# A change to a kernel

A Trainium2 kernel in raw Bass. Each change is traced through the code before it is run; then its result is given, and at the end why.

## The inputs

From the reference program:

~~~python
kernel_name = 'mk_adj_resnorm_d1_adj_r2_044b35'
_drawn_inputs = setup_inputs
def setup_inputs(seed: int=0):
    np.random.seed(seed)
    _w = jnp.asarray
    def _rec_inputs():
        import jax
        import jax.numpy as jnp
        _gk = jax.random.key(seed)
        x = -0.0005207 + 1.001 * jax.random.normal(jax.random.fold_in(_gk, 1), (4096, 128), jnp.float32)
        _a = jax.random.bernoulli(jax.random.fold_in(_gk, 2), 0.00390625, (4096, 4096))
        adj = _a.astype(jnp.int32)
        return (x, adj)
    x, adj = _rec_inputs()
    def _L0_gnn_setup():
        import jax, jax.numpy as jnp
        import numpy as np
        N = 4096
        IN_F = 128
        OUT_F = 128
        ALPHA = 0.2
        NEG_INF = -1000000000000.0
        def _xavier(key, shape, gain=1.414):
            fan_in, fan_out = (shape[0], shape[1])
            bound = gain * np.sqrt(6.0 / (fan_in + fan_out))
            return jax.random.uniform(key, shape, jnp.float32, -bound, bound)
        key = jax.random.key(seed)
        k1, k2, k3, k4 = jax.random.split(key, 4)
        inp = jax.random.normal(k1, (N, IN_F), jnp.float32)
        adj = jax.random.randint(k2, (N, N), 0, 2, jnp.int32)
        W = _xavier(k3, (IN_F, OUT_F))
        a = _xavier(k4, (2 * OUT_F, 1))
        return {'inp': inp, 'adj': adj, 'W': W, 'a': a}
    _L0_gnn_all = _L0_gnn_setup()
    _L0_gnn_in = {k: v for k, v in _L0_gnn_all.items() if k in ('W', 'a')}
    del _L0_gnn_all
    return {'x': x, 'adj': adj, 'L0_gnn_W': _L0_gnn_in['W'], 'L0_gnn_a': _L0_gnn_in['a']}
def setup_inputs(seed=0):
    import zlib
    import numpy as np
    out = dict(_drawn_inputs(seed))
    spreads = {}
    factors = {}
    for name, (base, spread) in spreads.items():
        noise = np.random.default_rng([zlib.crc32(name.encode()), seed]).standard_normal(out[name].shape)
        drawn = base * np.exp(spread * noise) if base else spread * noise
        out[name] = jnp.asarray(drawn.astype(out[name].dtype))
    for name, factor in factors.items():
        out[name] = (out[name] * factor).astype(out[name].dtype)
    return out
~~~

## The kernel

This version passes the check below.

~~~python
from contextlib import ExitStack
import numpy as np
import concourse.bass as bass
from concourse import mybir
F32 = mybir.dt.float32
BF16 = mybir.dt.bfloat16
I32 = mybir.dt.int32
ALU = mybir.AluOpType
ACT = mybir.ActivationFunctionType
AX = mybir.AxisListType
P = 128
N = 4096
TILES = 8
ROWS = TILES * P
CHUNKS = N // ROWS
STEPS = N // P
PAIR = 2
UNITS = STEPS // PAIR
ADJ_RING = 4
BODY = ADJ_RING
TURNS = UNITS // BODY
MASK_RING = 2
P_RING = 4
YW = P + 1
YS = 132
BANK = 512
SLOT = 256
ALPHA = 0.2
LIFT = 60.0
CUT = float(np.exp(np.float64(LIFT + 1.0)))
STEEP = 1.0e6
EPS = 1e-5
def gat_layer(nc, x_rows, x_cols, w_rows, w_cols, a_cols, identity, adj, out):
    with ExitStack() as ctx:
        def sb(name, shape, dt=F32):
            return ctx.enter_context(nc.sbuf_tensor(name, shape, dt))
        def sem(name):
            return ctx.enter_context(nc.semaphore(name))
        xT = sb("xT", [P, N])
        w_ext = sb("w_ext", [P, YW])
        wT = sb("wT", [P, P])
        a_sb = sb("a_sb", [P, 2])
        ident = sb("ident", [P, P])
        ones_row = sb("ones_row", [1, P])
        ones_sq = sb("ones_sq", [P, P])
        wa = sb("wa", [P, 2])
        wa1_wide = sb("wa1_wide", [P, P])
        x_sum = sb("x_sum", [P, 1])
        x_sum_wide = sb("x_sum_wide", [P, P])
        s2 = sb("s2", [P, STEPS])
        part_max = sb("part_max", [P, 1])
        top_one = sb("top_one", [1, 1])
        q_bias = sb("q_bias", [P, 1])
        f_bias = sb("f_bias", [P, 1])
        q = sb("q", [P, STEPS])
        f = sb("f", [P, STEPS])
        r = sb("r", [P, N])
        h_sum = sb("h_sum", [P, P])
        y = sb("y", [P, STEPS * YS])
        adj_ring = sb("adj_ring", [P, ADJ_RING, PAIR, ROWS], I32)
        mask_ring = sb("mask_ring", [P, MASK_RING, PAIR, ROWS], BF16)
        p_ring = sb("p_ring", [P, P_RING, ROWS])
        x_sb = sb("x_sb", [P, 2, ROWS])
        empty = sb("empty", [P, TILES])
        total = sb("total", [P, TILES])
        scale = sb("scale", [P, TILES])
        num = sb("num", [P, ROWS])
        exp_h = sb("exp_h", [P, ROWS])
        relu_h = sb("relu_h", [P, ROWS])
        elu_h = sb("elu_h", [P, ROWS])
        resid = sb("resid", [P, ROWS])
        stats = sb("stats", [P, TILES, 6])
        moments = sb("moments", [P, TILES, 2])
        eps_col = sb("eps_col", [P, 1])
        sigm_bias = sb("sigm_bias", [P, 1])
        std = sb("std", [P, TILES])
        rstd = sb("rstd", [P, TILES])
        res = sb("res", [P, 2, ROWS])
        ps = ctx.enter_context(nc.psum_tensor("ps", [P, 8 * BANK], F32))
        def acc(chunk):
            half = (chunk % 2) * 4 * BANK
            return ps[:, half:half + 4 * BANK].rearrange("p (n c) -> p n c", c=SLOT)
        y3 = y[:, :].rearrange("p (t c) -> p t c", c=YS)
        SPARE = 4 * BANK + YW + 3
        wa_ps = ps[:, SPARE:SPARE + 2]
        s2_ps = ps[:, SPARE + SLOT:SPARE + SLOT + STEPS]
        max_ps = ps[0:1, 0:P]
        top_ps = ps[:, BANK:BANK + 1]
        hsum_ps = ps[:, 2 * BANK:2 * BANK + P]
        w_landed = sem("w_landed")
        xT_landed = [sem(f"xT_landed{c}") for c in range(CHUNKS)]
        adj_landed = [sem(f"adj_landed{s}") for s in range(ADJ_RING)]
        x_landed = [sem("x_landed0"), sem("x_landed1")]
        stored = [sem("stored0"), sem("stored1")]
        consts_set = sem("consts_set")
        wa_summed = sem("wa_summed")
        wa_copied = sem("wa_copied")
        wa_spread = sem("wa_spread")
        xsum_done = sem("xsum_done")
        xsum_spread = sem("xsum_spread")
        s2_summed = sem("s2_summed")
        s2_copied = sem("s2_copied")
        part_max_done = sem("part_max_done")
        max_turned = sem("max_turned")
        top_found = sem("top_found")
        top_spread = sem("top_spread")
        bias_ready = sem("bias_ready")
        qf_ready = sem("qf_ready")
        s1_summed = sem("s1_summed")
        r_raw = sem("r_raw")
        r_ready = sem("r_ready")
        hsum_summed = sem("hsum_summed")
        hsum_copied = sem("hsum_copied")
        h_summed = sem("h_summed")
        y_ready = sem("y_ready")
        mask_ready = sem("mask_ready")
        p_ready = sem("p_ready")
        p_used = sem("p_used")
        empty_found = sem("empty_found")
        total_done = sem("total_done")
        scale_ready = sem("scale_ready")
        num_ready = sem("num_ready")
        exp_ready = sem("exp_ready")
        relu_ready = sem("relu_ready")
        elu_ready = sem("elu_ready")
        resid_ready = sem("resid_ready")
        stats_ready = sem("stats_ready")
        moments_ready = sem("moments_ready")
        std_ready = sem("std_ready")
        rstd_ready = sem("rstd_ready")
        res_ready = sem("res_ready")
        block = ctx.enter_context(nc.Block())
        @block.sync
        def _(sp):
            sp.dma_start(wT[:], w_cols).then_inc(w_landed, 16)
            sp.dma_start(a_sb[:], a_cols).then_inc(w_landed, 16)
            sp.dma_start(w_ext[:, 0:P], w_rows).then_inc(w_landed, 16)
            sp.dma_start(ident[:], identity).then_inc(w_landed, 16)
            for c in range(CHUNKS):
                sp.dma_start(xT[:, c * ROWS:(c + 1) * ROWS], x_cols[:, c * ROWS:(c + 1) * ROWS]).then_inc(xT_landed[c], 16)
            for s in range(ADJ_RING):
                sp.dma_start(adj_ring[:, s], adj[s]).then_inc(adj_landed[s], 16)
            with sp.Fori(1, CHUNKS * TURNS) as turn:
                for s in range(BODY):
                    sp.wait_ge(mask_ready, turn * BODY + (s - ADJ_RING + 1))
                    sp.dma_start(adj_ring[:, s], adj[bass.ds(turn * BODY + s, 1)].rearrange("u p k i -> p (u k) i")
                                 ).then_inc(adj_landed[s], 16)
        @block.gpsimd
        def _(pool):
            for c in range(2):
                pool.dma_start(x_sb[:, c], x_rows[c]).then_inc(x_landed[c], 16)
            for c in range(CHUNKS):
                pool.wait_ge(elu_ready, c + 1)
                pool.wait_ge(x_landed[c % 2], 16 * (c // 2 + 1))
                if c >= 1:
                    pool.wait_ge(res_ready, c)
                nc.gpsimd.tensor_tensor(resid[:], elu_h[:], x_sb[:, c % 2], ALU.add).then_inc(resid_ready, 1)
                if c + 2 < CHUNKS:
                    pool.wait_ge(resid_ready, c + 1)
                    pool.dma_start(x_sb[:, c % 2], x_rows[c + 2]).then_inc(x_landed[c % 2], 16)
                pool.wait_ge(res_ready, c + 1)
                pool.dma_start(out[c], res[:, c % 2]).then_inc(stored[c % 2], 16)
            for s in range(2):
                pool.wait_ge(stored[s], 16 * (CHUNKS // 2))
        @block.scalar
        def _(act):
            act.wait_ge(consts_set, 1)
            act.wait_ge(s2_copied, 1)
            act.wait_ge(bias_ready, 2)
            nc.scalar.activation(q[:], s2[:], ACT.Exp, bias=q_bias[:], scale=1.0 - ALPHA).then_inc(qf_ready, 1)
            nc.scalar.activation(f[:], s2[:], ACT.Exp, bias=f_bias[:], scale=ALPHA).then_inc(qf_ready, 1)
            for c in range(CHUNKS):
                act.wait_ge(s1_summed, c + 1)
                nc.scalar.activation(r[:, c * ROWS:(c + 1) * ROWS], ps[:, (c % 2) * 2 * BANK:(c % 2 + 1) * 2 * BANK], ACT.Exp,
                                     bias=q_bias[:], scale=-(1.0 - ALPHA)).then_inc(r_raw, 1)
            def mask(unit, s, landed):
                act.wait_ge(adj_landed[s], landed)
                nc.scalar.activation(mask_ring[:, s % MASK_RING], adj_ring[:, s], ACT.Sigmoid,
                                     bias=sigm_bias[:], scale=STEEP).then_inc(mask_ready, 1)
            def elu_parts(c):
                act.wait_ge(scale_ready, c + 1)
                act.wait_ge(num_ready, c + 1)
                if c >= 1:
                    act.wait_ge(elu_ready, c)
                for n in range(TILES):
                    cols = slice(n * P, (n + 1) * P)
                    e = nc.scalar.activation(exp_h[:, cols], num[:, cols], ACT.Exp, scale=scale[:, n:n + 1])
                e.then_inc(exp_ready, 1)
                for n in range(TILES):
                    cols = slice(n * P, (n + 1) * P)
                    e = nc.scalar.activation(relu_h[:, cols], num[:, cols], ACT.Relu, scale=scale[:, n:n + 1])
                e.then_inc(relu_ready, 1)
            def deviation(c):
                act.wait_ge(moments_ready, c + 1)
                nc.scalar.activation(std[:], moments[:, :, 1], ACT.Sqrt, bias=eps_col[:]).then_inc(std_ready, 1)
            for c in range(CHUNKS):
                for s in range(BODY):
                    unit = c * UNITS + s
                    if unit >= MASK_RING:
                        act.wait_ge(p_ready, PAIR * (unit - MASK_RING + 1))
                    mask(unit, s, 16 * (c * TURNS + 1))
                    if c >= 1 and s == 0:
                        elu_parts(c - 1)
                    if c >= 1 and s == 2:
                        deviation(c - 1)
                with act.Fori(c * TURNS + 1, (c + 1) * TURNS) as turn:
                    for s in range(BODY):
                        act.wait_ge(p_ready, turn * (PAIR * BODY) + PAIR * (s - MASK_RING + 1))
                        mask(None, s, turn * 16 + 16)
            elu_parts(CHUNKS - 1)
            deviation(CHUNKS - 1)
        @block.vector
        def _(dve):
            nc.vector.memset(ones_row[:], 1.0)
            nc.vector.memset(ones_sq[:], 1.0)
            nc.vector.memset(sigm_bias[:], -0.5 * STEEP)
            nc.vector.memset(eps_col[:], EPS).then_inc(consts_set, 1)
            dve.wait_ge(wa_summed, 1)
            nc.vector.tensor_copy(wa[:], wa_ps).then_inc(wa_copied, 1)
            dve.wait_ge(wa_copied, 1)
            dve.wait_ge(consts_set, 1)
            nc.vector.tensor_scalar(wa1_wide[:], ones_sq[:], wa[:, 0:1], None, ALU.mult).then_inc(wa_spread, 1)
            dve.wait_ge(w_landed, 64)
            nc.vector.tensor_copy(w_ext[:, P:YW], wa[:, 1:2]).then_inc(wa_spread, 1)
            for c in range(CHUNKS):
                dve.wait_ge(xT_landed[c], 16)
            nc.vector.reduce_sum(x_sum[:], xT[:], AX.X).then_inc(xsum_done, 1)
            dve.wait_ge(xsum_done, 1)
            nc.vector.tensor_scalar(x_sum_wide[:], ones_sq[:], x_sum[:, 0:1], None, ALU.mult).then_inc(xsum_spread, 1)
            dve.wait_ge(s2_summed, 1)
            nc.vector.reduce_max(part_max[:], s2_ps, AX.X).then_inc(part_max_done, 1)
            nc.vector.tensor_copy(s2[:], s2_ps).then_inc(s2_copied, 1)
            dve.wait_ge(max_turned, 1)
            nc.vector.reduce_max(top_one[:], max_ps, AX.X).then_inc(top_found, 1)
            dve.wait_ge(top_spread, 1)
            nc.vector.tensor_scalar(q_bias[:], top_ps, -(1.0 - ALPHA), LIFT, ALU.mult, ALU.add).then_inc(bias_ready, 1)
            nc.vector.tensor_scalar(f_bias[:], top_ps, -ALPHA, None, ALU.mult).then_inc(bias_ready, 1)
            dve.wait_ge(hsum_summed, 1)
            nc.vector.tensor_copy(h_sum[:], hsum_ps).then_inc(hsum_copied, 1)
            def cut_r(c):
                cols = r[:, c * ROWS:(c + 1) * ROWS]
                dve.wait_ge(r_raw, c + 1)
                nc.vector.tensor_scalar(cols, cols, CUT, None, ALU.min).then_inc(r_ready, 1)
            def make_y(c):
                t = slice(c * TILES, (c + 1) * TILES)
                dve.wait_ge(h_summed, c + 1)
                dve.wait_ge(qf_ready, 2)
                nc.vector.tensor_tensor(y3[:, t, 0:P], acc(1)[:, :, 0:P],
                                        f[:, t].unsqueeze(2).broadcast_to([P, TILES, P]), ALU.mult).then_inc(y_ready, 1)
                nc.vector.tensor_copy(y3[:, t, P], f[:, t]).then_inc(y_ready, 1)
            cut_r(0)
            make_y(0)
            def weigh(rows, k, q_col):
                slot = k % P_RING
                m = mask_ring[:, (k // PAIR) % MASK_RING, k % PAIR]
                nc.vector.scalar_tensor_tensor(p_ring[:, slot], rows, q_col, m, ALU.max, ALU.mult).then_inc(p_ready, 1)
            def totals(c):
                a = acc(c)
                dve.wait_ge(p_used, (c + 1) * STEPS)
                nc.vector.tensor_scalar(empty[:], a[:, :, P], 0.0, None, ALU.is_equal).then_inc(empty_found, 1)
                dve.wait_ge(empty_found, c + 1)
                nc.vector.scalar_tensor_tensor(total[:], empty[:], float(N), a[:, :, P], ALU.mult, ALU.add).then_inc(total_done, 1)
                dve.wait_ge(total_done, c + 1)
                nc.vector.reciprocal(scale[:], total[:]).then_inc(scale_ready, 1)
                dve.wait_ge(hsum_copied, 1)
                if c >= 1:
                    dve.wait_ge(relu_ready, c)
                for n in range(TILES):
                    u = nc.vector.scalar_tensor_tensor(num[:, n * P:(n + 1) * P], h_sum[:], empty[:, n:n + 1], a[:, n, 0:P],
                                                       ALU.mult, ALU.add)
                u.then_inc(num_ready, 1)
            def elu(c):
                dve.wait_ge(exp_ready, c + 1)
                dve.wait_ge(relu_ready, c + 1)
                if c >= 1:
                    dve.wait_ge(resid_ready, c)
                nc.vector.scalar_tensor_tensor(elu_h[:], exp_h[:], 1.0, relu_h[:], ALU.min, ALU.add).then_inc(elu_ready, 1)
            def row_moments(c):
                dve.wait_ge(resid_ready, c + 1)
                for n in range(TILES):
                    u = nc.vector.bn_stats(stats[:, n], resid[:, n * P:(n + 1) * P])
                u.then_inc(stats_ready, 1)
                dve.wait_ge(stats_ready, c + 1)
                for n in range(TILES):
                    u = nc.vector.bn_aggr(moments[:, n], stats[:, n])
                u.then_inc(moments_ready, 1)
            def normalise(c):
                dve.wait_ge(std_ready, c + 1)
                nc.vector.reciprocal(rstd[:], std[:]).then_inc(rstd_ready, 1)
                dve.wait_ge(rstd_ready, c + 1)
                if c >= 2:
                    dve.wait_ge(stored[c % 2], 16 * (c // 2))
                for n in range(TILES):
                    cols = slice(n * P, (n + 1) * P)
                    u = nc.vector.tensor_scalar(res[:, c % 2, cols], resid[:, cols], moments[:, n, 0:1], rstd[:, n:n + 1],
                                                ALU.subtract, ALU.mult)
                u.then_inc(res_ready, 1)
            for c in range(CHUNKS):
                rows = r[:, c * ROWS:(c + 1) * ROWS]
                dve.wait_ge(r_ready, c + 1)
                for k in range(PAIR * BODY):
                    step = c * STEPS + k
                    if k % PAIR == 0:
                        dve.wait_ge(mask_ready, step // PAIR + 1)
                    if step >= P_RING:
                        dve.wait_ge(p_used, step - P_RING + 1)
                    weigh(rows, k, q[:, k:k + 1])
                    if c == 0 and k in (1, 3, 5):
                        make_y((k + 1) // 2)
                        cut_r((k + 1) // 2)
                    if c >= 1 and k == 0:
                        totals(c - 1)
                    if c >= 1 and k == 3:
                        elu(c - 1)
                    if c >= 1 and k == 4:
                        row_moments(c - 1)
                    if c >= 1 and k == 7:
                        normalise(c - 1)
                with dve.Fori(1, TURNS) as turn:
                    for k in range(PAIR * BODY):
                        if k % PAIR == 0:
                            dve.wait_ge(mask_ready, turn * BODY + (c * UNITS + k // PAIR + 1))
                        dve.wait_ge(p_used, turn * (PAIR * BODY) + (c * STEPS + k - P_RING + 1))
                        weigh(rows, k, q[:, bass.ds(turn * (PAIR * BODY) + k, 1)])
            c = CHUNKS - 1
            totals(c)
            elu(c)
            row_moments(c)
            normalise(c)
        @block.tensor
        def _(pe):
            pe.wait_ge(w_landed, 64)
            nc.tensor.matmul(wa_ps, wT[:], a_sb[:], start=True, stop=True).then_inc(wa_summed, 1)
            pe.wait_ge(wa_copied, 1)
            for t in range(STEPS):
                if t % TILES == 0:
                    pe.wait_ge(xT_landed[t // TILES], 16)
                m = nc.tensor.matmul(s2_ps[:, t:t + 1], xT[:, t * P:(t + 1) * P], wa[:, 1:2], start=True, stop=True)
            m.then_inc(s2_summed, 1)
            pe.wait_ge(part_max_done, 1)
            nc.tensor.transpose(max_ps, part_max[:], ident[:]).then_inc(max_turned, 1)
            pe.wait_ge(xsum_spread, 1)
            nc.tensor.matmul(hsum_ps, x_sum_wide[:], w_ext[:, 0:P], start=True, stop=True).then_inc(hsum_summed, 1)
            pe.wait_ge(top_found, 1)
            nc.tensor.matmul(top_ps, ones_row[:], top_one[:], start=True, stop=True).then_inc(top_spread, 1)
            pe.wait_ge(wa_spread, 2)
            def s1_rows(c):
                for half in range(2):
                    cols = slice(c * ROWS + half * BANK, c * ROWS + (half + 1) * BANK)
                    bank = (c % 2) * 2 + half
                    m = nc.tensor.matmul(ps[:, bank * BANK:(bank + 1) * BANK], wa1_wide[:], xT[:, cols], start=True, stop=True)
                m.then_inc(s1_summed, 1)
            def h_tiles(c):
                for n in range(TILES):
                    t = c * TILES + n
                    m = nc.tensor.matmul(acc(1)[:, n, 0:P], xT[:, t * P:(t + 1) * P], w_ext[:, 0:P], start=True, stop=True)
                m.then_inc(h_summed, 1)
            pe.wait_ge(bias_ready, 2)
            pe.wait_ge(s2_copied, 1)
            s1_rows(0)
            h_tiles(0)
            pe.wait_ge(hsum_copied, 1)
            s1_rows(1)
            for c in (2, 3):
                pe.wait_ge(r_raw, c - 1)
                s1_rows(c)
            pe.wait_ge(r_raw, CHUNKS)
            def add_up(c, k, y_tile, first):
                for n in range(TILES):
                    m = nc.tensor.matmul(acc(c)[:, n, 0:YW], p_ring[:, k % P_RING, n * P:(n + 1) * P], y_tile,
                                         start=(first and n % 2 == 0), stop=True, skip_group_check=True)
                m.then_inc(p_used, 1)
            for c in range(CHUNKS):
                if c >= 2:
                    pe.wait_ge(num_ready, c - 1)
                for k in range(PAIR * BODY):
                    if c == 0 and k == 0:
                        pe.wait_ge(y_ready, 2)
                    pe.wait_ge(p_ready, c * STEPS + k + 1)
                    add_up(c, k, y3[:, k, 0:YW], k == 0)
                    if c == 0 and k in (0, 2, 4):
                        pe.wait_ge(y_ready, k + 2)
                        h_tiles(k // 2 + 1)
                if c == 0:
                    pe.wait_ge(y_ready, 2 * CHUNKS)
                with pe.Fori(1, TURNS) as turn:
                    for k in range(PAIR * BODY):
                        pe.wait_ge(p_ready, turn * (PAIR * BODY) + (c * STEPS + k + 1))
                        add_up(c, k, y[:, bass.ds(turn * (PAIR * BODY * YS) + k * YS, YW)], False)
def kernel(x, adj, L0_gnn_W, L0_gnn_a):
    import concourse.bacc as bacc
    from concourse.bass_utils import run_bass_kernel_spmd
    x, adj, W, a = (np.asarray(v) for v in (x, adj, L0_gnn_W, L0_gnn_a))
    v = adj.reshape(CHUNKS, P, TILES, CHUNKS, P, TILES // PAIR, PAIR)
    v = np.ascontiguousarray(v.transpose(0, 3, 5, 4, 6, 2, 1)).reshape(CHUNKS * UNITS, P, PAIR, ROWS)
    arrays = {
        "x_rows": x.reshape(CHUNKS, P, ROWS),
        "x_cols": np.ascontiguousarray(x.reshape(CHUNKS, P, TILES, P).transpose(3, 0, 2, 1)).reshape(P, N),
        "w_rows": W,
        "w_cols": np.ascontiguousarray(W.T),
        "a_cols": np.ascontiguousarray(a.reshape(2, P).T),
        "identity": np.eye(P, dtype=np.float32),
        "adj": v,
    }
    nc = bacc.Bacc("TRN2", target_bir_lowering=False, num_devices=1)
    aps = [nc.dram_tensor(n, list(v.shape), mybir.dt.from_np(v.dtype), kind="ExternalInput").ap() for n, v in arrays.items()]
    out = nc.dram_tensor("out", [CHUNKS, P, ROWS], F32, kind="ExternalOutput").ap()
    gat_layer(nc, *aps, out)
    result = run_bass_kernel_spmd(nc, [arrays], core_ids=[0])
    return result.results[0]["out"].reshape(N, P)
~~~

## The check

Each version is built for the chip and then run in the instruction-level simulator with its race detector on. The run must end, and the outputs must be finite and agree with the reference within bounds. A version can fail by a data race, a semaphore race, a deadlock, NaN or inf, wrong values, a read of memory that it has not written, or a refusal by the build. The simulator fills memory that was never written with NaN and refuses most reads of bytes that still belong to an earlier tile.

## Change 1, to the kernel above

~~~diff
--- before.py
+++ after.py
@@ -19,8 +19,14 @@
 ADJ_RING = 4
 BODY = ADJ_RING
 TURNS = UNITS // BODY
-MASK_RING = 2
-P_RING = 4
+MASK_RING = BODY
+P_RING = PAIR * BODY
+GROUP = 2
+GROUPS = TILES // GROUP
+GROUPED = 4
+H_AT = [0, 3, 5]
+Y_AT = [2, 5, 7]
+TOTALS_AT = 7
 YW = P + 1
 YS = 132
 BANK = 512
@@ -37,7 +43,7 @@
         def sem(name):
             return ctx.enter_context(nc.semaphore(name))
         xT = sb("xT", [P, N])
-        w_ext = sb("w_ext", [P, YW])
+        w_sb = sb("w_sb", [P, P])
         wT = sb("wT", [P, P])
         a_sb = sb("a_sb", [P, 2])
         ident = sb("ident", [P, P])
@@ -45,9 +51,9 @@
         ones_sq = sb("ones_sq", [P, P])
         wa = sb("wa", [P, 2])
         wa1_wide = sb("wa1_wide", [P, P])
-        x_sum = sb("x_sum", [P, 1])
+        halves = sb("halves", [P, N // 2])
+        table_junk = sb("table_junk", [P, 1])
         x_sum_wide = sb("x_sum_wide", [P, P])
-        s2 = sb("s2", [P, STEPS])
         part_max = sb("part_max", [P, 1])
         top_one = sb("top_one", [1, 1])
         q_bias = sb("q_bias", [P, 1])
@@ -80,26 +86,29 @@
         def acc(chunk):
             half = (chunk % 2) * 4 * BANK
             return ps[:, half:half + 4 * BANK].rearrange("p (n c) -> p n c", c=SLOT)
+        def s1_ps(chunk):
+            bank = 4 + 2 * (chunk % 2)
+            return ps[:, bank * BANK:(bank + 2) * BANK]
         y3 = y[:, :].rearrange("p (t c) -> p t c", c=YS)
-        SPARE = 4 * BANK + YW + 3
-        wa_ps = ps[:, SPARE:SPARE + 2]
-        s2_ps = ps[:, SPARE + SLOT:SPARE + SLOT + STEPS]
-        max_ps = ps[0:1, 0:P]
-        top_ps = ps[:, BANK:BANK + 1]
-        hsum_ps = ps[:, 2 * BANK:2 * BANK + P]
+        last_bank = ps[:, 7 * BANK:8 * BANK]
+        s2_ps = last_bank[:, 0:STEPS]
+        wa_ps = last_bank[:, STEPS:STEPS + 2]
+        top_ps = last_bank[:, STEPS + 2:STEPS + 3]
+        max_ps = last_bank[0:1, P:2 * P]
+        hsum_ps = acc(1)[:, 0, P:2 * P]
         w_landed = sem("w_landed")
         xT_landed = [sem(f"xT_landed{c}") for c in range(CHUNKS)]
         adj_landed = [sem(f"adj_landed{s}") for s in range(ADJ_RING)]
         x_landed = [sem("x_landed0"), sem("x_landed1")]
         stored = [sem("stored0"), sem("stored1")]
+        last_stored = sem("last_stored")
         consts_set = sem("consts_set")
         wa_summed = sem("wa_summed")
         wa_copied = sem("wa_copied")
-        wa_spread = sem("wa_spread")
+        wa1_spread = sem("wa1_spread")
         xsum_done = sem("xsum_done")
         xsum_spread = sem("xsum_spread")
         s2_summed = sem("s2_summed")
-        s2_copied = sem("s2_copied")
         part_max_done = sem("part_max_done")
         max_turned = sem("max_turned")
         top_found = sem("top_found")
@@ -113,9 +122,11 @@
         hsum_copied = sem("hsum_copied")
         h_summed = sem("h_summed")
         y_ready = sem("y_ready")
+        first_mask = sem("first_mask")
         mask_ready = sem("mask_ready")
         p_ready = sem("p_ready")
         p_used = sem("p_used")
+        last_sums = sem("last_sums")
         empty_found = sem("empty_found")
         total_done = sem("total_done")
         scale_ready = sem("scale_ready")
@@ -124,18 +135,16 @@
         relu_ready = sem("relu_ready")
         elu_ready = sem("elu_ready")
         resid_ready = sem("resid_ready")
+        last_resid = sem("last_resid")
         stats_ready = sem("stats_ready")
         moments_ready = sem("moments_ready")
         std_ready = sem("std_ready")
         rstd_ready = sem("rstd_ready")
         res_ready = sem("res_ready")
+        last_res_ready = sem("last_res_ready")
         block = ctx.enter_context(nc.Block())
         @block.sync
         def _(sp):
-            sp.dma_start(wT[:], w_cols).then_inc(w_landed, 16)
-            sp.dma_start(a_sb[:], a_cols).then_inc(w_landed, 16)
-            sp.dma_start(w_ext[:, 0:P], w_rows).then_inc(w_landed, 16)
-            sp.dma_start(ident[:], identity).then_inc(w_landed, 16)
             for c in range(CHUNKS):
                 sp.dma_start(xT[:, c * ROWS:(c + 1) * ROWS], x_cols[:, c * ROWS:(c + 1) * ROWS]).then_inc(xT_landed[c], 16)
             for s in range(ADJ_RING):
@@ -145,11 +154,30 @@
                     sp.wait_ge(mask_ready, turn * BODY + (s - ADJ_RING + 1))
                     sp.dma_start(adj_ring[:, s], adj[bass.ds(turn * BODY + s, 1)].rearrange("u p k i -> p (u k) i")
                                  ).then_inc(adj_landed[s], 16)
+            for half in range(2):
+                cols = slice(half * ROWS // 2, (half + 1) * ROWS // 2)
+                sp.wait_ge(last_res_ready, half + 1)
+                sp.dma_start(out[CHUNKS - 1][:, cols], res[:, (CHUNKS - 1) % 2, cols]).then_inc(last_stored, 16)
+            sp.wait_ge(last_stored, 32)
         @block.gpsimd
         def _(pool):
             for c in range(2):
                 pool.dma_start(x_sb[:, c], x_rows[c]).then_inc(x_landed[c], 16)
             for c in range(CHUNKS):
+                pool.wait_ge(xT_landed[c], 16)
+            width = N // 2
+            nc.gpsimd.tensor_tensor(halves[:, 0:width], xT[:, 0:width], xT[:, width:N], ALU.add).then_inc(xsum_done, 1)
+            folds = 1
+            while width > 1:
+                width //= 2
+                pool.wait_ge(xsum_done, folds)
+                nc.gpsimd.tensor_tensor(halves[:, 0:width], halves[:, 0:width], halves[:, width:2 * width], ALU.add
+                                        ).then_inc(xsum_done, 1)
+                folds += 1
+            pool.wait_ge(xsum_done, folds)
+            pool.wait_ge(consts_set, 1)
+            nc.gpsimd.tensor_scalar(x_sum_wide[:], ones_sq[:], halves[:, 0:1], None, ALU.mult).then_inc(xsum_spread, 1)
+            for c in range(CHUNKS - 1):
                 pool.wait_ge(elu_ready, c + 1)
                 pool.wait_ge(x_landed[c % 2], 16 * (c // 2 + 1))
                 if c >= 1:
@@ -160,55 +188,70 @@
                     pool.dma_start(x_sb[:, c % 2], x_rows[c + 2]).then_inc(x_landed[c % 2], 16)
                 pool.wait_ge(res_ready, c + 1)
                 pool.dma_start(out[c], res[:, c % 2]).then_inc(stored[c % 2], 16)
-            for s in range(2):
-                pool.wait_ge(stored[s], 16 * (CHUNKS // 2))
+            pool.wait_ge(stored[0], 32)
+            pool.wait_ge(stored[1], 16)
         @block.scalar
         def _(act):
+            act.dma_start(wT[:], w_cols).then_inc(w_landed, 16)
+            act.dma_start(a_sb[:], a_cols).then_inc(w_landed, 16)
+            act.dma_start(w_sb[:], w_rows).then_inc(w_landed, 16)
+            act.dma_start(ident[:], identity).then_inc(w_landed, 16)
             act.wait_ge(consts_set, 1)
-            act.wait_ge(s2_copied, 1)
+            nc.scalar.activation(table_junk[:], eps_col[:], ACT.Exp)
             act.wait_ge(bias_ready, 2)
-            nc.scalar.activation(q[:], s2[:], ACT.Exp, bias=q_bias[:], scale=1.0 - ALPHA).then_inc(qf_ready, 1)
-            nc.scalar.activation(f[:], s2[:], ACT.Exp, bias=f_bias[:], scale=ALPHA).then_inc(qf_ready, 1)
-            for c in range(CHUNKS):
+            nc.scalar.activation(q[:], s2_ps, ACT.Exp, bias=q_bias[:], scale=1.0 - ALPHA).then_inc(qf_ready, 1)
+            nc.scalar.activation(f[:], s2_ps, ACT.Exp, bias=f_bias[:], scale=ALPHA).then_inc(qf_ready, 1)
+            def make_r(c):
                 act.wait_ge(s1_summed, c + 1)
-                nc.scalar.activation(r[:, c * ROWS:(c + 1) * ROWS], ps[:, (c % 2) * 2 * BANK:(c % 2 + 1) * 2 * BANK], ACT.Exp,
+                nc.scalar.activation(r[:, c * ROWS:(c + 1) * ROWS], s1_ps(c), ACT.Exp,
                                      bias=q_bias[:], scale=-(1.0 - ALPHA)).then_inc(r_raw, 1)
-            def mask(unit, s, landed):
+            make_r(0)
+            make_r(1)
+            def mask(s, landed, count=1):
                 act.wait_ge(adj_landed[s], landed)
-                nc.scalar.activation(mask_ring[:, s % MASK_RING], adj_ring[:, s], ACT.Sigmoid,
-                                     bias=sigm_bias[:], scale=STEEP).then_inc(mask_ready, 1)
-            def elu_parts(c):
-                act.wait_ge(scale_ready, c + 1)
-                act.wait_ge(num_ready, c + 1)
-                if c >= 1:
-                    act.wait_ge(elu_ready, c)
-                for n in range(TILES):
+                nc.scalar.activation(mask_ring[:, s], adj_ring[:, s], ACT.Sigmoid,
+                                     bias=sigm_bias[:], scale=STEEP).then_inc(mask_ready, count)
+            def elu_parts(g, before, tiles):
+                act.wait_ge(scale_ready, g + 1)
+                act.wait_ge(num_ready, g + 1)
+                if before:
+                    act.wait_ge(elu_ready, before)
+                for n in tiles:
                     cols = slice(n * P, (n + 1) * P)
                     e = nc.scalar.activation(exp_h[:, cols], num[:, cols], ACT.Exp, scale=scale[:, n:n + 1])
                 e.then_inc(exp_ready, 1)
-                for n in range(TILES):
+                for n in tiles:
                     cols = slice(n * P, (n + 1) * P)
                     e = nc.scalar.activation(relu_h[:, cols], num[:, cols], ACT.Relu, scale=scale[:, n:n + 1])
                 e.then_inc(relu_ready, 1)
-            def deviation(c):
-                act.wait_ge(moments_ready, c + 1)
+            def deviation(c, groups):
+                act.wait_ge(moments_ready, groups)
                 nc.scalar.activation(std[:], moments[:, :, 1], ACT.Sqrt, bias=eps_col[:]).then_inc(std_ready, 1)
             for c in range(CHUNKS):
                 for s in range(BODY):
                     unit = c * UNITS + s
+                    if unit == 0:
+                        act.wait_ge(first_mask, 1)
+                        continue
                     if unit >= MASK_RING:
                         act.wait_ge(p_ready, PAIR * (unit - MASK_RING + 1))
-                    mask(unit, s, 16 * (c * TURNS + 1))
-                    if c >= 1 and s == 0:
-                        elu_parts(c - 1)
+                    mask(s, 16 * (c * TURNS + 1), 2 if unit == 1 else 1)
                     if c >= 1 and s == 2:
-                        deviation(c - 1)
+                        elu_parts(c - 1, c - 1, range(TILES))
+                    if c >= 1 and s == 3:
+                        deviation(c - 1, c)
                 with act.Fori(c * TURNS + 1, (c + 1) * TURNS) as turn:
                     for s in range(BODY):
                         act.wait_ge(p_ready, turn * (PAIR * BODY) + PAIR * (s - MASK_RING + 1))
-                        mask(None, s, turn * 16 + 16)
-            elu_parts(CHUNKS - 1)
-            deviation(CHUNKS - 1)
+                        mask(s, turn * 16 + 16)
+                if c == 0:
+                    make_r(2)
+                    make_r(3)
+            nc.scalar.activation(table_junk[:], eps_col[:], ACT.Exp)
+            for g in range(GROUPS):
+                elu_parts(CHUNKS - 1 + g, CHUNKS - 1, range(g * GROUP, (g + 1) * GROUP))
+            nc.scalar.activation(table_junk[:], eps_col[:], ACT.Sqrt)
+            deviation(CHUNKS - 1, CHUNKS - 1 + GROUPS)
         @block.vector
         def _(dve):
             nc.vector.memset(ones_row[:], 1.0)
@@ -219,24 +262,16 @@
             nc.vector.tensor_copy(wa[:], wa_ps).then_inc(wa_copied, 1)
             dve.wait_ge(wa_copied, 1)
             dve.wait_ge(consts_set, 1)
-            nc.vector.tensor_scalar(wa1_wide[:], ones_sq[:], wa[:, 0:1], None, ALU.mult).then_inc(wa_spread, 1)
-            dve.wait_ge(w_landed, 64)
-            nc.vector.tensor_copy(w_ext[:, P:YW], wa[:, 1:2]).then_inc(wa_spread, 1)
-            for c in range(CHUNKS):
-                dve.wait_ge(xT_landed[c], 16)
-            nc.vector.reduce_sum(x_sum[:], xT[:], AX.X).then_inc(xsum_done, 1)
-            dve.wait_ge(xsum_done, 1)
-            nc.vector.tensor_scalar(x_sum_wide[:], ones_sq[:], x_sum[:, 0:1], None, ALU.mult).then_inc(xsum_spread, 1)
+            nc.vector.tensor_scalar(wa1_wide[:], ones_sq[:], wa[:, 0:1], None, ALU.mult).then_inc(wa1_spread, 1)
             dve.wait_ge(s2_summed, 1)
             nc.vector.reduce_max(part_max[:], s2_ps, AX.X).then_inc(part_max_done, 1)
-            nc.vector.tensor_copy(s2[:], s2_ps).then_inc(s2_copied, 1)
             dve.wait_ge(max_turned, 1)
             nc.vector.reduce_max(top_one[:], max_ps, AX.X).then_inc(top_found, 1)
             dve.wait_ge(top_spread, 1)
             nc.vector.tensor_scalar(q_bias[:], top_ps, -(1.0 - ALPHA), LIFT, ALU.mult, ALU.add).then_inc(bias_ready, 1)
             nc.vector.tensor_scalar(f_bias[:], top_ps, -ALPHA, None, ALU.mult).then_inc(bias_ready, 1)
-            dve.wait_ge(hsum_summed, 1)
-            nc.vector.tensor_copy(h_sum[:], hsum_ps).then_inc(hsum_copied, 1)
+            dve.wait_ge(adj_landed[0], 16)
+            nc.vector.tensor_scalar(mask_ring[:, 0], adj_ring[:, 0], 0.0, None, ALU.is_gt).then_inc(first_mask, 1)
             def cut_r(c):
                 cols = r[:, c * ROWS:(c + 1) * ROWS]
                 dve.wait_ge(r_raw, c + 1)
@@ -245,88 +280,123 @@
                 t = slice(c * TILES, (c + 1) * TILES)
                 dve.wait_ge(h_summed, c + 1)
                 dve.wait_ge(qf_ready, 2)
-                nc.vector.tensor_tensor(y3[:, t, 0:P], acc(1)[:, :, 0:P],
+                nc.vector.tensor_tensor(y3[:, t, 0:P], acc(min(c, 1))[:, :, 0:P],
                                         f[:, t].unsqueeze(2).broadcast_to([P, TILES, P]), ALU.mult).then_inc(y_ready, 1)
                 nc.vector.tensor_copy(y3[:, t, P], f[:, t]).then_inc(y_ready, 1)
+            make_y(0)
             cut_r(0)
-            make_y(0)
             def weigh(rows, k, q_col):
-                slot = k % P_RING
                 m = mask_ring[:, (k // PAIR) % MASK_RING, k % PAIR]
-                nc.vector.scalar_tensor_tensor(p_ring[:, slot], rows, q_col, m, ALU.max, ALU.mult).then_inc(p_ready, 1)
-            def totals(c):
+                nc.vector.scalar_tensor_tensor(p_ring[:, k % P_RING], rows, q_col, m, ALU.max, ALU.mult).then_inc(p_ready, 1)
+            def totals(c, g, before, tiles):
                 a = acc(c)
-                dve.wait_ge(p_used, (c + 1) * STEPS)
-                nc.vector.tensor_scalar(empty[:], a[:, :, P], 0.0, None, ALU.is_equal).then_inc(empty_found, 1)
-                dve.wait_ge(empty_found, c + 1)
-                nc.vector.scalar_tensor_tensor(total[:], empty[:], float(N), a[:, :, P], ALU.mult, ALU.add).then_inc(total_done, 1)
-                dve.wait_ge(total_done, c + 1)
-                nc.vector.reciprocal(scale[:], total[:]).then_inc(scale_ready, 1)
+                t = slice(tiles[0], tiles[-1] + 1)
+                nc.vector.tensor_scalar(empty[:, t], a[:, t, P], 0.0, None, ALU.is_equal).then_inc(empty_found, 1)
+                dve.wait_ge(empty_found, g + 1)
+                nc.vector.scalar_tensor_tensor(total[:, t], empty[:, t], float(N), a[:, t, P], ALU.mult, ALU.add
+                                               ).then_inc(total_done, 1)
+                dve.wait_ge(total_done, g + 1)
+                nc.vector.reciprocal(scale[:, t], total[:, t]).then_inc(scale_ready, 1)
                 dve.wait_ge(hsum_copied, 1)
-                if c >= 1:
-                    dve.wait_ge(relu_ready, c)
-                for n in range(TILES):
+                if before:
+                    dve.wait_ge(relu_ready, before)
+                for n in tiles:
                     u = nc.vector.scalar_tensor_tensor(num[:, n * P:(n + 1) * P], h_sum[:], empty[:, n:n + 1], a[:, n, 0:P],
                                                        ALU.mult, ALU.add)
                 u.then_inc(num_ready, 1)
-            def elu(c):
-                dve.wait_ge(exp_ready, c + 1)
-                dve.wait_ge(relu_ready, c + 1)
-                if c >= 1:
-                    dve.wait_ge(resid_ready, c)
-                nc.vector.scalar_tensor_tensor(elu_h[:], exp_h[:], 1.0, relu_h[:], ALU.min, ALU.add).then_inc(elu_ready, 1)
-            def row_moments(c):
-                dve.wait_ge(resid_ready, c + 1)
-                for n in range(TILES):
+            def elu(g, before, tiles):
+                cols = slice(tiles[0] * P, (tiles[-1] + 1) * P)
+                dve.wait_ge(exp_ready, g + 1)
+                dve.wait_ge(relu_ready, g + 1)
+                if before:
+                    dve.wait_ge(resid_ready, before)
+                nc.vector.scalar_tensor_tensor(elu_h[:, cols], exp_h[:, cols], 1.0, relu_h[:, cols], ALU.min, ALU.add
+                                               ).then_inc(elu_ready, 1)
+            def row_moments(g, tiles):
+                for n in tiles:
                     u = nc.vector.bn_stats(stats[:, n], resid[:, n * P:(n + 1) * P])
                 u.then_inc(stats_ready, 1)
-                dve.wait_ge(stats_ready, c + 1)
-                for n in range(TILES):
+                dve.wait_ge(stats_ready, g + 1)
+                for n in tiles:
                     u = nc.vector.bn_aggr(moments[:, n], stats[:, n])
                 u.then_inc(moments_ready, 1)
-            def normalise(c):
+            def inverse_deviation(c):
                 dve.wait_ge(std_ready, c + 1)
                 nc.vector.reciprocal(rstd[:], std[:]).then_inc(rstd_ready, 1)
                 dve.wait_ge(rstd_ready, c + 1)
-                if c >= 2:
-                    dve.wait_ge(stored[c % 2], 16 * (c // 2))
-                for n in range(TILES):
+            def normalise(c, tiles):
+                for n in tiles:
                     cols = slice(n * P, (n + 1) * P)
                     u = nc.vector.tensor_scalar(res[:, c % 2, cols], resid[:, cols], moments[:, n, 0:1], rstd[:, n:n + 1],
                                                 ALU.subtract, ALU.mult)
-                u.then_inc(res_ready, 1)
+                return u
             for c in range(CHUNKS):
                 rows = r[:, c * ROWS:(c + 1) * ROWS]
                 dve.wait_ge(r_ready, c + 1)
                 for k in range(PAIR * BODY):
                     step = c * STEPS + k
-                    if k % PAIR == 0:
+                    if step == 0:
+                        dve.wait_ge(first_mask, 1)
+                    elif step % PAIR == 0:
                         dve.wait_ge(mask_ready, step // PAIR + 1)
                     if step >= P_RING:
                         dve.wait_ge(p_used, step - P_RING + 1)
                     weigh(rows, k, q[:, k:k + 1])
-                    if c == 0 and k in (1, 3, 5):
-                        make_y((k + 1) // 2)
-                        cut_r((k + 1) // 2)
-                    if c >= 1 and k == 0:
-                        totals(c - 1)
-                    if c >= 1 and k == 3:
-                        elu(c - 1)
-                    if c >= 1 and k == 4:
-                        row_moments(c - 1)
-                    if c >= 1 and k == 7:
-                        normalise(c - 1)
-                with dve.Fori(1, TURNS) as turn:
+                    if c == 0 and k in Y_AT:
+                        make_y(Y_AT.index(k) + 1)
+                    if c == 0 and k == 7:
+                        dve.wait_ge(hsum_summed, 1)
+                        nc.vector.tensor_copy(h_sum[:], hsum_ps).then_inc(hsum_copied, 1)
+                        cut_r(1)
+                    if c >= 1 and k == TOTALS_AT:
+                        dve.wait_ge(p_used, c * STEPS)
+                        totals(c - 1, c - 1, c - 1, range(TILES))
+                def turn_of_steps(turn, between):
                     for k in range(PAIR * BODY):
                         if k % PAIR == 0:
                             dve.wait_ge(mask_ready, turn * BODY + (c * UNITS + k // PAIR + 1))
                         dve.wait_ge(p_used, turn * (PAIR * BODY) + (c * STEPS + k - P_RING + 1))
                         weigh(rows, k, q[:, bass.ds(turn * (PAIR * BODY) + k, 1)])
+                        if between:
+                            between(k)
+                def last_stages(k):
+                    if k == 1:
+                        elu(c - 1, c - 1, range(TILES))
+                    if k == 4:
+                        dve.wait_ge(resid_ready, c)
+                        row_moments(c - 1, range(TILES))
+                    if k == 6:
+                        inverse_deviation(c - 1)
+                        if c - 1 >= 2:
+                            dve.wait_ge(stored[(c - 1) % 2], 16 * ((c - 1) // 2))
+                        normalise(c - 1, range(TILES)).then_inc(res_ready, 1)
+                if c >= 1:
+                    turn_of_steps(1, last_stages)
+                with dve.Fori(2 if c >= 1 else 1, TURNS) as turn:
+                    turn_of_steps(turn, None)
+                if c == 0:
+                    cut_r(2)
+                    cut_r(3)
             c = CHUNKS - 1
-            totals(c)
-            elu(c)
-            row_moments(c)
-            normalise(c)
+            def last_moments(g):
+                tiles = range(g * GROUP, (g + 1) * GROUP)
+                cols = slice(g * GROUP * P, (g + 1) * GROUP * P)
+                elu(c + g, c, tiles)
+                dve.wait_ge(elu_ready, c + g + 1)
+                nc.vector.tensor_tensor(resid[:, cols], elu_h[:, cols], x_sb[:, c % 2, cols], ALU.add).then_inc(last_resid, 1)
+                dve.wait_ge(last_resid, g + 1)
+                row_moments(c + g, tiles)
+            dve.wait_ge(x_landed[c % 2], 32)
+            for g in range(GROUPS):
+                dve.wait_ge(last_sums, g + 1)
+                totals(c, c + g, c, range(g * GROUP, (g + 1) * GROUP))
+                if g >= 1:
+                    last_moments(g - 1)
+            last_moments(GROUPS - 1)
+            inverse_deviation(c)
+            dve.wait_ge(stored[c % 2], 16)
+            for half in range(2):
+                normalise(c, range(half * TILES // 2, (half + 1) * TILES // 2)).then_inc(last_res_ready, 1)
         @block.tensor
         def _(pe):
             pe.wait_ge(w_landed, 64)
@@ -337,56 +407,72 @@
                     pe.wait_ge(xT_landed[t // TILES], 16)
                 m = nc.tensor.matmul(s2_ps[:, t:t + 1], xT[:, t * P:(t + 1) * P], wa[:, 1:2], start=True, stop=True)
             m.then_inc(s2_summed, 1)
-            pe.wait_ge(part_max_done, 1)
-            nc.tensor.transpose(max_ps, part_max[:], ident[:]).then_inc(max_turned, 1)
-            pe.wait_ge(xsum_spread, 1)
-            nc.tensor.matmul(hsum_ps, x_sum_wide[:], w_ext[:, 0:P], start=True, stop=True).then_inc(hsum_summed, 1)
-            pe.wait_ge(top_found, 1)
-            nc.tensor.matmul(top_ps, ones_row[:], top_one[:], start=True, stop=True).then_inc(top_spread, 1)
-            pe.wait_ge(wa_spread, 2)
             def s1_rows(c):
                 for half in range(2):
                     cols = slice(c * ROWS + half * BANK, c * ROWS + (half + 1) * BANK)
-                    bank = (c % 2) * 2 + half
-                    m = nc.tensor.matmul(ps[:, bank * BANK:(bank + 1) * BANK], wa1_wide[:], xT[:, cols], start=True, stop=True)
+                    m = nc.tensor.matmul(s1_ps(c)[:, half * BANK:(half + 1) * BANK], wa1_wide[:], xT[:, cols],
+                                         start=True, stop=True)
                 m.then_inc(s1_summed, 1)
             def h_tiles(c):
                 for n in range(TILES):
                     t = c * TILES + n
-                    m = nc.tensor.matmul(acc(1)[:, n, 0:P], xT[:, t * P:(t + 1) * P], w_ext[:, 0:P], start=True, stop=True)
+                    m = nc.tensor.matmul(acc(min(c, 1))[:, n, 0:P], xT[:, t * P:(t + 1) * P], w_sb[:],
+                                         start=True, stop=True)
                 m.then_inc(h_summed, 1)
-            pe.wait_ge(bias_ready, 2)
-            pe.wait_ge(s2_copied, 1)
+            pe.wait_ge(part_max_done, 1)
+            nc.tensor.transpose(max_ps, part_max[:], ident[:]).then_inc(max_turned, 1)
+            pe.wait_ge(wa1_spread, 1)
             s1_rows(0)
+            pe.wait_ge(consts_set, 1)
+            pe.wait_ge(top_found, 1)
+            nc.tensor.matmul(top_ps, ones_row[:], top_one[:], start=True, stop=True).then_inc(top_spread, 1)
             h_tiles(0)
-            pe.wait_ge(hsum_copied, 1)
+            pe.wait_ge(qf_ready, 2)
             s1_rows(1)
-            for c in (2, 3):
-                pe.wait_ge(r_raw, c - 1)
-                s1_rows(c)
-            pe.wait_ge(r_raw, CHUNKS)
-            def add_up(c, k, y_tile, first):
-                for n in range(TILES):
+            def add_up(c, k, tiles, y_tile, first):
+                for n in tiles:
                     m = nc.tensor.matmul(acc(c)[:, n, 0:YW], p_ring[:, k % P_RING, n * P:(n + 1) * P], y_tile,
                                          start=(first and n % 2 == 0), stop=True, skip_group_check=True)
-                m.then_inc(p_used, 1)
+                return m
             for c in range(CHUNKS):
+                if c == 1:
+                    pe.wait_ge(r_raw, CHUNKS)
                 if c >= 2:
                     pe.wait_ge(num_ready, c - 1)
                 for k in range(PAIR * BODY):
                     if c == 0 and k == 0:
                         pe.wait_ge(y_ready, 2)
                     pe.wait_ge(p_ready, c * STEPS + k + 1)
-                    add_up(c, k, y3[:, k, 0:YW], k == 0)
-                    if c == 0 and k in (0, 2, 4):
-                        pe.wait_ge(y_ready, k + 2)
-                        h_tiles(k // 2 + 1)
+                    add_up(c, k, range(TILES), y3[:, k, 0:YW], k == 0).then_inc(p_used, 1)
+                    if c == 0 and k in H_AT:
+                        nodes = H_AT.index(k) + 1
+                        pe.wait_ge(r_raw, 2)
+                        pe.wait_ge(y_ready, 2 * nodes)
+                        if nodes == CHUNKS - 1:
+                            pe.wait_ge(xsum_spread, 1)
+                            nc.tensor.matmul(hsum_ps, x_sum_wide[:], w_sb[:], start=True, stop=True
+                                             ).then_inc(hsum_summed, 1)
+                        h_tiles(nodes)
                 if c == 0:
                     pe.wait_ge(y_ready, 2 * CHUNKS)
-                with pe.Fori(1, TURNS) as turn:
+                    pe.wait_ge(hsum_copied, 1)
+                    s1_rows(2)
+                    s1_rows(3)
+                turns = TURNS - 1 if c == CHUNKS - 1 else TURNS
+                with pe.Fori(1, turns) as turn:
                     for k in range(PAIR * BODY):
                         pe.wait_ge(p_ready, turn * (PAIR * BODY) + (c * STEPS + k + 1))
-                        add_up(c, k, y[:, bass.ds(turn * (PAIR * BODY * YS) + k * YS, YW)], False)
+                        add_up(c, k, range(TILES), y[:, bass.ds(turn * (PAIR * BODY * YS) + k * YS, YW)], False
+                               ).then_inc(p_used, 1)
+            c = CHUNKS - 1
+            for k in range(STEPS - PAIR * BODY, STEPS - GROUPED):
+                pe.wait_ge(p_ready, c * STEPS + k + 1)
+                add_up(c, k, range(TILES), y3[:, k, 0:YW], False).then_inc(p_used, 1)
+            pe.wait_ge(p_ready, CHUNKS * STEPS)
+            for g in range(GROUPS):
+                for k in range(STEPS - GROUPED, STEPS):
+                    m = add_up(c, k, range(g * GROUP, (g + 1) * GROUP), y3[:, k, 0:YW], False)
+                m.then_inc(last_sums, 1)
 def kernel(x, adj, L0_gnn_W, L0_gnn_a):
     import concourse.bacc as bacc
     from concourse.bass_utils import run_bass_kernel_spmd
~~~

### Trace

1. The diff, in order.
 - Constants: `MASK_RING` 2→4, `P_RING` 4→8; new `GROUP`, `H_AT`, `Y_AT`, `TOTALS_AT = 7`.
 - Buffers: `w_sb` replaces `w_ext`; `halves` and `table_junk` are new; `x_sum` and `s2` go.
 - PSUM: `s1_ps` takes banks 4-5 or 6-7; s2, wa, top and max move to bank 7; hsum goes to bank 4, columns 128-255.
 - Semaphores: `first_mask`, `last_sums`, `last_resid`, `last_res_ready`, `last_stored`, `wa1_spread`.
 - sync: weight loads leave, the last store arrives.
 - gpsimd: it sums `xT` by folding and serves three chunks.
 - scalar: weight loads, `make_r`, unit 0 skipped, `elu_parts` at s=2, `deviation` at s=3.
 - vector: first mask, `totals` at k=7, later stages inside turn 1, grouped tail.
 - tensor: a new order, h tiles at k=0,3,5, grouped last sums.

2. Space: xT 16, r 16, y 16.5, adj_ring 32, mask_ring 16, p_ring 32, x_sb 8, halves 8, five 4 KiB work buffers 20, res 8: about 172.5 KiB plus a few KiB of small tiles. This is well below the 208 KiB or so that the Trainium skill's SBUF page leaves usable.

3. Does bank 7 collide during setup? `reduce_max(part_max...)` reads s2 after `s2_summed`, and the transpose into bank 7 waits `part_max_done`. `top_ps` is written after `top_found`, so the read of `max_ps` is over. Scalar reads `s2_ps` after `bias_ready` 2, so vector has finished with `top_ps`. `s1_rows(1)`, which overwrites bank 7, waits `qf_ready` 2. Each later `start=True` in bank 7 clears bits and not data, by the Trainium skill's PSUM page, so s2 survives the transpose and the top matmul. Closed.

4. Do h tiles collide with make_y or make_r? `h_tiles(0)` uses banks 0-3, and `add_up(0, 0)` waits `y_ready` 2. `h_tiles(1)` uses banks 4-7 after `r_raw` 2 and `y_ready` 2. Nodes 2 and 3 wait `y_ready` 4 and 6. The hsum matmul precedes `h_tiles(3)`, which writes columns 0-127 and 256-383 of bank 4, leaving 128-255 alone. Vector copies hsum after `make_y(3)`, which waits `h_summed` 4, so tensor has left bank 4; `s1_rows(2)` waits `y_ready` 8 and `hsum_copied`. These waits cover every shared bank here.

5. The gpsimd folds: each waits the preceding `xsum_done` count, the two halves are disjoint, and `x_sum_wide` waits `consts_set`. All operands are in SBUF, legal for that engine. The weights land under `w_landed` 64, waited by tensor before its first matmul.

6. Does chunk 0 start? Vector writes mask slot 0 after `adj_landed[0]` 16 and raises `first_mask`. Scalar skips unit 0 after `act.wait_ge(first_mask, 1)`; unit 1 raises `mask_ready` by 2. Thus `mask_ready` is 2 after unit 1, 3 after unit 2 and 4 after unit 3: the total always equals units done, with no surplus. Sync's wait for 1 is met only after unit 1, hence after vector's read of slot 0. The Trainium skill's overview gives compute increments as 1; nothing printed shows whether the builder refuses 2, so this stays a small doubt.

7. Rings in chunk 0: unit 4 waits `p_ready` 2, the two weighs that read mask slot 0. Step 8 (turn 1, k=0) waits `p_used` 8+0-8+1 = 1. Turn 3, k=7 is step 31 and waits 24. `make_y(1)` after k=2 needs `h_summed` 2, which tensor raises after step 0. Scalar runs `make_r(2)`, `make_r(3)` after its chunk 0 loop, and `s1_summed` 3, 4 come from tensor before its loop. Chunk 0 completes with `mask_ready` 16 and `p_ready` 32.

8. Chunk 1 on scalar. s=0 gives `mask_ready` 17, s=1 gives 18, s=2 gives 19. Right after that mask, in the same trip, stands `if c >= 1 and s == 2: elu_parts(c - 1, c - 1, range(TILES))`. It begins with `act.wait_ge(scale_ready, g + 1)`, g=0, so `scale_ready` must be 1. The mask of s=3 is issued only in the following trip.

9. Who raises `scale_ready`? Only `totals`, through `reciprocal(scale[:, t], ...)`. For chunk 0 it is called in vector's chunk 1 under `if c >= 1 and k == TOTALS_AT`, with `TOTALS_AT = 7`, after `weigh` of k=7. Could vector reach k=7 with three masks? Steps 32 to 37 (k=0..5) need `mask_ready` 17, 18 and 19 at k=0, 2, 4, all met. At k=6, step=38 is even, so `dve.wait_ge(mask_ready, step // PAIR + 1)` asks for 38//2+1 = 20.

10. The 20th count is the mask of unit 19, s=3 of chunk 1, which scalar issues after `elu_parts(0)`. Scalar waits for `scale_ready` 1, vector waits for `mask_ready` 20, and each comes after the other's wait in program order. Could another engine raise either? `mask_ready` is incremented only in `mask`, `scale_ready` only in `totals`. No schedule breaks the circle. Sync, tensor and gpsimd only stop behind it.

11. The next stage has the same shape. `deviation(c - 1, c)` at s=3 waits `moments_ready` 1, raised by `row_moments` at turn 1, k=4. Vector's turn 1, k=0 asks for `mask_ready` 4+16+0+1 = 21, a mask in scalar's `Fori`, which comes after `deviation`. The old code had `totals` at k=0 and `elu_parts` at s=0, and all stages up to `normalise` at k=7 fitted in the opening body; the new positions put the producer beyond the masks that scalar has issued.

12. The tail: `p_used` ends at 124, and vector's largest wait is 127-7 = 120; `last_sums` reaches 4, one per group. `totals` of a group writes its own columns of `scale`. No fault appears there, and the run would not reach it.

13. Weighing: setup and chunk 0 are ordered by the waits in steps 3 to 7, so no race shows before chunk 1. The circle of steps 8 to 10 is certain on every schedule; the increment of 2 is only a doubt about the builder. The forecast is a hang in the opening body of chunk 1, with scalar in `elu_parts(0)` and vector before `weigh` of k=6.

Verdict before the run: it deadlocks (chance of passing: 3 in 100).

### Result

The version deadlocked.

~~~text
DeadlockException: Deadlock detected!
simulate(): machine quiescent with 40 timeline(s) still parked — deadlock:
  Core 0: DVE waits for ACT, ACT waits for DVE.
  The program has branches, so an instruction said to be still to come may never run.
  Core 0: DVE is stuck at I-622 (EventSemaphore, just before kernel.py:290): mask_ready (Sem135) is 19 and must be >= 20. ACT I-253 (Activation, kernel.py:212) would add 1, b
~~~

## Trying a fix

Steps 8 to 10 found this circle: ACT stands in `elu_parts(0)` with `mask_ready` at 19, while DVE needs 20 before k=6. Step 11 has the twin at `deviation`. Both calls need later places on scalar, so scalar's turn 1 must be peeled as vector's is.

~~~diff
--- before.py
+++ after.py
@@ -237,9 +237,13 @@
                         act.wait_ge(p_ready, PAIR * (unit - MASK_RING + 1))
                     mask(s, 16 * (c * TURNS + 1), 2 if unit == 1 else 1)
-                    if c >= 1 and s == 2:
+                    if c >= 1 and s == 3:
                         elu_parts(c - 1, c - 1, range(TILES))
-                    if c >= 1 and s == 3:
-                        deviation(c - 1, c)
-                with act.Fori(c * TURNS + 1, (c + 1) * TURNS) as turn:
+                if c >= 1:
+                    turn = c * TURNS + 1
+                    for s in range(BODY):
+                        act.wait_ge(p_ready, turn * (PAIR * BODY) + PAIR * (s - MASK_RING + 1))
+                        mask(s, turn * 16 + 16)
+                    deviation(c - 1, c)
+                with act.Fori(c * TURNS + (2 if c >= 1 else 1), (c + 1) * TURNS) as turn:
                     for s in range(BODY):
                         act.wait_ge(p_ready, turn * (PAIR * BODY) + PAIR * (s - MASK_RING + 1))
~~~

In chunk 1, mask 20 now precedes `elu_parts(0)`, so vector reaches `totals` at k=7. Masks 21 to 24 precede `deviation`, so `row_moments` at turn 1, k=4 can run; their largest `p_ready` wait is 40, met before `totals`. The `Fori` then covers turns 2 and 3 of the chunk. The new risk is an off-by-one in the peeled counts; the grouped tail and the unread `table_junk` writes were hidden by the hang. Chance of passing: 88 in 100.

The patched version passed the check.

The run confirms the patch in the simulator; the patched version was not run on a chip. It cures the circle without undoing the change. "must be peeled" holds only while vector keeps its order; moving its stages earlier would be another way, which was not run. "`table_junk` writes were hidden by the hang" fits only the later two: the first precedes `act.wait_ge(bias_ready, 2)` and had run.

## Why change 1 failed

The rule comes from the code: each engine's waits stand in its program order, and here each engine's increment lies behind its own wait for the other. In the passing kernel `totals` stood at k=0 and `elu_parts` at s=0, so no further mask was needed between them. A chip would hang on the same program; this is not run.

The trace in hindsight. The trace's forecast was right, and steps 8 to 10 decided it. The doubt in step 6 over an increment of 2 is settled for the build and the simulator: units 0 to 18 give 19 only if unit 1 counts for 2. Step 11's second circle, `deviation` before mask 21, was masked by the first; the patched version does not have it, because it issues masks 21 to 24 first.

To carry over. When a change moves a stage later on one engine, recount how many items the partner engine must already have issued for that engine to arrive there, and check that the partner's own wait for that stage comes after those items in its program order.
